# A change to a kernel

A Trainium2 kernel in Tile for eight cores. Each change is traced through the code before it is run; then its result is given, and at the end why.

## The inputs

From the reference program:

~~~python
kernel_name = 'mk_early_fusion_d2_tok_img256_r4_f450c7'
~~~

The reference program's inputs, by name, type and shape, before any split over the cores:

~~~text
x: bfloat16 [8, 64, 128, 64]
txt: bfloat16 [8, 32, 64]
L0_tok_W: bfloat16 [64, 1152]
L0_attn_w_qkv: bfloat16 [64, 192]
L0_attn_b_qkv: bfloat16 [192]
L0_attn_w_out: bfloat16 [64, 64]
L0_attn_b_out: bfloat16 [64]
L0_ffn_gate_w: bfloat16 [64, 16]
L0_ffn_gate_b: bfloat16 [16]
L0_ffn_w1: bfloat16 [16, 64, 128]
L0_ffn_b1: bfloat16 [16, 128]
L0_ffn_w2: bfloat16 [16, 128, 64]
L0_ffn_b2: bfloat16 [16, 64]
L0_ffn_gamma: bfloat16 [64]
L0_ffn_beta: bfloat16 [64]
L1_attn_E: bfloat16 [64, 256]
L1_attn_Dx: bfloat16 [256, 64]
L1_attn_Dy: bfloat16 [256, 64]
L1_ffn_Wg: bfloat16 [8, 64]
L1_ffn_bg: bfloat16 [8]
L1_ffn_W1: bfloat16 [8, 256, 64]
L1_ffn_b1: bfloat16 [8, 256]
L1_ffn_W2: bfloat16 [8, 64, 256]
L1_ffn_b2: bfloat16 [8, 64]
~~~

## The kernel

This version passes the check below.

~~~python
import numpy as np
import ml_dtypes
from concourse import mybir
import concourse.bass as bass
F32 = mybir.dt.float32
BF16 = mybir.dt.bfloat16
ACT = mybir.ActivationFunctionType
ALU = mybir.AluOpType
EPS = 1e-5
T = 1056
NT = 9
SAFE = 87.5
def input_shard_spec():
    b8 = (("core_a", "core_b", "hbm"), None, None)
    return {"x": b8 + (None,), "txt": b8}
def kernel(tc, ins, outs):
    nc = tc.nc
    out = outs[0]
    bfnp = ml_dtypes.bfloat16
    t = np.arange(16)[None, :]
    f = np.arange(9)[:, None]
    dft = np.concatenate([np.cos(2 * np.pi * t * f / 16) / 4, -np.sin(2 * np.pi * t * f / 16) / 4], 0)
    hi = dft.astype(bfnp).astype(np.float32)
    lo = (dft - hi)
    dft2 = np.concatenate([hi, lo], 0)
    dft2 = dft2.reshape(36, 2, 2, 4).transpose(0, 2, 1, 3).reshape(36, 16).astype(bfnp)
    s_ = np.arange(128)[:, None]
    tau = np.arange(256)[None, :]
    m0 = np.where(tau > s_, 0.97 ** (np.maximum(tau - 1 - s_, 0).astype(np.float64)), 0.0).astype(bfnp)
    c_dft = nc.inline_tensor(np.ascontiguousarray(dft2), name="c_dft")
    c_mask = nc.inline_tensor(np.ascontiguousarray(m0), name="c_mask")
    dct = np.broadcast_to(0.97 ** np.arange(256, dtype=np.float64), (128, 256)).astype(bfnp)
    dcs = (0.97 ** (255 - np.arange(256, dtype=np.float64))).reshape(2, 128).T.astype(np.float32)
    c_dct = nc.inline_tensor(np.ascontiguousarray(dct), name="c_dct")
    c_dcs = nc.inline_tensor(np.ascontiguousarray(dcs), name="c_dcs")
    c_idf = nc.inline_tensor(np.eye(128, dtype=np.float32), name="c_idf")
    c_idb = nc.inline_tensor(np.eye(128).astype(bfnp), name="c_idb")
    c_cen = nc.inline_tensor((np.eye(64) - 1.0 / 64).astype(bfnp), name="c_cen")
    from contextlib import ExitStack
    with ExitStack() as es:
        cp = es.enter_context(tc.tile_pool(name="const", bufs=1))
        wp = es.enter_context(tc.tile_pool(name="work", bufs=2))
        pp = es.enter_context(tc.tile_pool(name="pexp", bufs=3))
        ps = es.enter_context(tc.tile_pool(name="ps", bufs=2, space=bass.MemoryType.PSUM))
        dp = es.enter_context(tc.tile_pool(name="dram", bufs=1, space=bass.MemoryType.DRAM))
        def wk(shape, dt=F32):
            tag = "wk"
            if tail_mode[0]:
                wk_ctr[0] += 1
                tag = ("wk", "sc", "wk", "sc", "wk", "O")[wk_ctr[0] % 6]
            n = {"wk": 3, "sc": 2, "O": 1}[tag]
            p = ps.tile(shape, dt, tag=tag, name=tag, bufs=n)
            used = slots[tag]
            if cur[0] and len(used) >= n:
                cur[0].t = max(cur[0].t, touch.get(used[-n], 0.0) + LAT)
            used.append(p[:].tensor.name)
            return p
        tail_mode = [False]
        wk_ctr = [0]
        slots = {"wk": [], "sc": [], "O": []}
        touch = {}
        cur = [None]
        def scp(shape=(128, 2, 512), dt=F32):
            return ps.tile(list(shape), dt, tag="sc", name="sc", bufs=2)
        nc.scalar.preload_act_table_set("natural_log_exp_and_others")
        x = ins["x"]
        wl = cp.tile([36, 64, 64], BF16, name="wl")
        wsrc = ins["L0_tok_W"].rearrange("o (r c) -> r o c", c=64)
        nc.sync.dma_start(out=wl[0:18], in_=wsrc)
        nc.scalar.dma_start(out=wl[18:36], in_=wsrc)
        dftt = cp.tile([36, 16], BF16, name="dftt")
        nc.gpsimd.dma_start(out=dftt[:], in_=c_dft[:, :])
        X = cp.tile([128, 17, 4, 64], BF16, name="X")
        xs = x[0].rearrange("c (s tp j) v -> tp c s (j v)", tp=2, j=4)
        for q in range(2):
            for tp in range(2):
                eng = nc.sync if tp == 0 else nc.scalar
                eng.dma_start(out=X[tp * 64:(tp + 1) * 64, q * 8:(q + 1) * 8].rearrange("p s j v -> p s (j v)"), in_=xs[tp, :, q * 8:(q + 1) * 8])
        for tp in range(2):
            nc.gpsimd.dma_start(out=X[tp * 64:(tp + 1) * 64, 16], in_=x[0, :, 127:128, :].to_broadcast([64, 4, 64]))
        idf = cp.tile([128, 128], F32, name="idf")
        nc.gpsimd.dma_start(out=idf[:], in_=c_idf[:, :])
        idb = cp.tile([128, 128], BF16, name="idb")
        nc.sync.dma_start(out=idb[:], in_=c_idb[:, :])
        wqkv = cp.tile([65, 192], BF16, name="wqkv")
        nc.sync.dma_start(out=wqkv[0:64], in_=ins["L0_attn_w_qkv"][:, :])
        nc.sync.dma_start(out=wqkv[64:65], in_=ins["L0_attn_b_qkv"][None, :])
        txb = cp.tile([32, 64], BF16, name="txb")
        nc.sync.dma_start(out=txb[:], in_=ins["txt"][0])
        wo = cp.tile([65, 64], BF16, name="wo")
        nc.sync.dma_start(out=wo[0:64], in_=ins["L0_attn_w_out"][:, :])
        nc.sync.dma_start(out=wo[64:65], in_=ins["L0_attn_b_out"][None, :])
        gw0 = cp.tile([65, 16], BF16, name="gw0")
        nc.sync.dma_start(out=gw0[0:64], in_=ins["L0_ffn_gate_w"][:, :])
        nc.sync.dma_start(out=gw0[64:65], in_=ins["L0_ffn_gate_b"][None, :])
        w1a = cp.tile([128, 16, 128], BF16, name="w1a")
        nc.vector.memset(w1a[64:128], 0.0)
        nc.gpsimd.dma_start(out=w1a[0:64], in_=ins["L0_ffn_w1"].rearrange("e h f -> h e f"))
        nc.gpsimd.dma_start(out=w1a[64:65], in_=ins["L0_ffn_b1"][None, :, :])
        w2a = cp.tile([128, 16, 64], BF16, name="w2a")
        nc.gpsimd.dma_start(out=w2a[:], in_=ins["L0_ffn_w2"].rearrange("e f h -> f e h"))
        b2a = cp.tile([16, 64], BF16, name="b2a")
        nc.sync.dma_start(out=b2a[:], in_=ins["L0_ffn_b2"][:, :])
        gb = cp.tile([128, 2, 64], BF16, name="gb")
        nc.sync.dma_start(out=gb[:, 0], in_=ins["L0_ffn_gamma"][:].partition_broadcast(128))
        nc.sync.dma_start(out=gb[:, 1], in_=ins["L0_ffn_beta"][:].partition_broadcast(128))
        Er = cp.tile([64, 256], BF16, name="Er")
        nc.sync.dma_start(out=Er[:], in_=ins["L1_attn_E"][:, :])
        cen = cp.tile([64, 64], BF16, name="cen")
        nc.sync.dma_start(out=cen[:], in_=c_cen[:, :])
        Dr = cp.tile([128, 4, 64], BF16, name="Dr")
        nc.gpsimd.dma_start(out=Dr[:, 0:2], in_=ins["L1_attn_Dx"].rearrange("(k p) d -> p k d", p=128))
        nc.gpsimd.dma_start(out=Dr[:, 2:4], in_=ins["L1_attn_Dy"].rearrange("(k p) d -> p k d", p=128))
        mask = cp.tile([128, 256], BF16, name="mask")
        nc.sync.dma_start(out=mask[:], in_=c_mask[:, :])
        dct = cp.tile([128, 256], BF16, name="dct")
        nc.sync.dma_start(out=dct[:], in_=c_dct[:, :])
        dcs = cp.tile([128, 2], F32, name="dcs")
        nc.sync.dma_start(out=dcs[:], in_=c_dcs[:, :])
        wgr = cp.tile([8, 64], BF16, name="wgr")
        nc.sync.dma_start(out=wgr[:], in_=ins["L1_ffn_Wg"][:, :])
        gw1 = cp.tile([65, 8], BF16, name="gw1")
        nc.sync.dma_start(out=gw1[64:65], in_=ins["L1_ffn_bg"][None, :])
        W1r = cp.tile([128, 16, 64], BF16, name="W1r")
        nc.gpsimd.dma_start(out=W1r[:], in_=ins["L1_ffn_W1"].rearrange("e (k p) d -> p (e k) d", p=128))
        W2r = cp.tile([64, 8, 256], BF16, name="W2r")
        nc.gpsimd.dma_start(out=W2r[:], in_=ins["L1_ffn_W2"].rearrange("e d h -> d e h"))
        w1b = cp.tile([128, 16, 128], BF16, name="w1b")
        nc.vector.memset(w1b[64:128], 0.0)
        nc.sync.dma_start(out=w1b[64:65], in_=ins["L1_ffn_b1"].rearrange("e (k p) -> (e k) p", p=128)[None, :, :])
        b2b = cp.tile([8, 64], BF16, name="b2b")
        nc.sync.dma_start(out=b2b[:], in_=ins["L1_ffn_b2"][:, :])
        epst = cp.tile([128, 4], F32, name="epst")
        nc.vector.memset(epst[:, 0:1], EPS)
        nc.vector.memset(epst[:, 1:2], EPS * EPS)
        onesb = cp.tile([128, 128], BF16, name="onesb")
        nc.vector.memset(onesb[:], 1.0)
        o64 = cp.tile([64, 1], BF16, name="o64")
        nc.vector.memset(o64[:], 1.0 / 64)
        epsr = cp.tile([128, 256], F32, name="epsr")
        nc.gpsimd.memset(epsr[:], 1e-12)
        x1T = cp.tile([104, T], BF16, name="x1T")
        nc.vector.memset(x1T[64:104], 0.0)
        nc.vector.memset(x1T[64:65], 1.0)
        qM = [cp.tile([128, 2, 4, 256], BF16, name="qM%d" % i) for i in range(2)]
        for i in range(2):
            nc.vector.memset(qM[i][:], 0.0)
        negh = cp.tile([128, NT], F32, name="negh")
        nc.vector.memset(negh[:], -0.5)
        ring = [cp.tile([128, 256], BF16, name="ring%d" % i) for i in range(6)]
        for r_ in ring:
            nc.gpsimd.memset(r_[64:128], 0.0)
            nc.gpsimd.memset(r_[64:65], 1.0)
        rings = list(ring)
        pw = wk([128, 64, 8])
        for o in range(64):
            for tp in range(2):
                nc.tensor.matmul(pw[tp * 64:(tp + 1) * 64, o, :], lhsT=wl[:, o, :], rhs=dftt[:, tp * 8:(tp + 1) * 8], start=True, stop=True, skip_group_check=True)
        weff = cp.tile([128, 8, 64], BF16, name="weff")
        pwv = pw[:].rearrange("p o k -> p k o")
        nc.vector.tensor_copy(weff[:, 0:4], pwv[:, 0:4])
        nc.scalar.copy(weff[:, 4:8], pwv[:, 4:8])
        h = cp.tile([128, NT, 64], F32, name="h")
        emb = cp.tile([128, 32, 16], F32, name="emb")
        for vh in range(2):
            pe = wk([128, 16, 16])
            for k in range(8):
                s, jj = k // 4, k % 4
                for g in range(2):
                    v0 = g * 32 + vh * 16
                    nc.tensor.matmul(pe[g * 64:(g + 1) * 64], lhsT=weff[:, k, :], rhs=X[:, s:s + 16, jj, v0:v0 + 16], start=(k == 0), stop=(k == 7), skip_group_check=True)
            (nc.scalar.copy if vh else nc.vector.tensor_copy)(emb[:, vh * 16:(vh + 1) * 16].rearrange("p v n -> p n v"), pe[:])
        pes = [scp([128, 4, 64]) for g in range(2)]
        for g in range(2):
            for r in range(4):
                nc.tensor.transpose(pes[g][:, r], emb[g * 64:(g + 1) * 64, r * 8:(r + 1) * 8, :].rearrange("p v n -> p (v n)"), idf[g * 64:(g + 1) * 64, g * 64:(g + 1) * 64])
        nc.vector.memset(h[:, 8], 0.0)
        nc.vector.tensor_copy(h[0:32, 8], txb[:])
        wqp = cp.tile([104, 2, 2, 4, 32], BF16, name="wqp")
        nc.vector.memset(wqp[:], 0.0)
        nc.vector.memset(wqp[64:65, 1, :, :, 8:9], 1.0)
        nc.vector.tensor_copy(wqp[96:104, 0, :, :, 8], idb[96:104, 96:104].rearrange("p (h g) -> p h g", h=2))
        for a in range(2):
            nc.vector.tensor_copy(wqp[0:65, a, :, :, 0:8], wqkv[:, a * 64:(a + 1) * 64].rearrange("p (h g d) -> p h g d", h=2, g=4))
        vA = cp.tile([128, 8, 8, 9], BF16, name="vA")
        nc.gpsimd.memset(vA[:], 1.0)
        vX = cp.tile([128, 2, 4, 9], BF16, name="vX")
        nc.gpsimd.memset(vX[:], 0.0)
        kX = cp.tile([128, 2, 128], BF16, name="kX")
        nc.gpsimd.memset(kX[:], 0.0)
        for g in range(4):
            nc.gpsimd.memset(vX[32 * g:32 * g + 32, :, g, 8:9], 1.0)
        wsq = cp.tile([65, 128], BF16, name="wsq")
        nc.vector.tensor_tensor(wsq[:], wqkv[:, 0:128], wqkv[:, 0:128], ALU.mult)
        pb = wk([1, 128])
        nc.tensor.matmul(pb[:], lhsT=onesb[0:65, 0:1], rhs=wsq[:], start=True, stop=True)
        fb = cp.tile([1, 18], F32, name="fb")
        nc.vector.tensor_reduce(out=fb[:, 0:16], in_=pb[:].rearrange("p (h d) -> p h d", d=8), axis=mybir.AxisListType.X, op=ALU.add)
        nc.vector.tensor_tensor(fb[:, 0:8], fb[:, 0:8], fb[:, 8:16], ALU.mult)
        nc.vector.tensor_reduce(out=fb[:, 16:17], in_=fb[:, 0:8], axis=mybir.AxisListType.X, op=ALU.max)
        flag = cp.tile([1, 1], mybir.dt.int32, name="flag")
        nc.vector.tensor_scalar(flag[:], fb[:, 16:17], SAFE, None, ALU.is_gt)
        fv = nc.values_load(flag[0:1, 0:1], engines=(mybir.EngineType.PE, mybir.EngineType.DVE), min_val=0, max_val=1)
        def rsq(dst, src, bias):
            P = src.shape[0]
            nc.scalar.activation(dst, src, ACT.Ln, bias=bias[0:P])
            nc.scalar.activation(dst, dst, ACT.Exp, scale=-0.5)
        def rsq_pool(dst, src, eps):
            P, n = src.shape[0], src.shape[1]
            nc.gpsimd.tensor_scalar(dst, src, eps, 1.0, ALU.add, ALU.mult)
            nc.gpsimd.tensor_tensor(dst, dst, negh[0:P, 0:n], ALU.pow)
        def stats(src, P, nt, nm):
            st = wp.tile([128, NT, 6], F32, name="st" + nm)
            mv = wp.tile([128, NT, 2], F32, name="mv" + nm, bufs=4)
            for i in range(nt):
                nc.vector.bn_stats(st[0:P, i], src[0:P, i])
                nc.vector.bn_aggr(mv[0:P, i], st[0:P, i])
            return mv
        def ln(src, P, nt, nm, act=False, dt=BF16):
            mv = stats(src, P, nt, nm)
            r = wp.tile([128, NT], F32, name="r" + nm, bufs=4)
            if act:
                rsq(r[0:P, 0:nt], mv[0:P, 0:nt, 1], epst[:, 0:1])
            else:
                rsq_pool(r[0:P, 0:nt], mv[0:P, 0:nt, 1], EPS)
            o = wp.tile([128, NT, 64], dt, name="ln" + nm)
            for i in range(nt):
                (nc.vector if act or i == 0 else nc.gpsimd).tensor_scalar(o[0:P, i], src[0:P, i], mv[0:P, i, 0:1], r[0:P, i:i + 1], ALU.subtract, ALU.mult)
            return o, mv, r
        def to_T(src, P, nt, dst, D=64, eng=None):
            for i0 in range(0, nt, 4):
                n = min(4, nt - i0)
                p = wk([128, 1024], BF16)
                for i in range(n):
                    nc.tensor.transpose(p[0:D, i * P:(i + 1) * P], src[0:P, i0 + i], idb[0:P, 0:P])
                (eng or nc.vector.tensor_copy)(dst[:, i0 * P:(i0 + n) * P], p[0:D, 0:n * P])
        x1 = cp.tile([128, NT, 64], BF16, name="x1")
        rr = {}
        for src, i0, n, P in ((h[:, 8:9], 8, 1, 32), (pes[0], 0, 4, 128), (pes[1], 4, 4, 128)):
            mv = stats(src, P, n, "1_%d" % i0)
            r = wp.tile([128, NT], F32, name="r1_%d" % i0)
            rsq(r[0:P, 0:n], mv[0:P, 0:n, 1], epst[:, 0:1])
            if i0 == 4:
                nm = wp.tile([128, NT], F32, name="nm_%d" % i0)
                nc.vector.scalar_tensor_tensor(nm[0:P, 0:n], mv[0:P, 0:n, 0], -1.0, r[0:P, 0:n], ALU.mult, ALU.mult)
                for i in range(n):
                    nc.scalar.activation(x1[0:P, i0 + i], src[0:P, i], ACT.Identity, bias=nm[0:P, i:i + 1], scale=r[0:P, i:i + 1])
            else:
                for i in range(n):
                    nc.vector.tensor_scalar(x1[0:P, i0 + i], src[0:P, i], mv[0:P, i, 0:1], r[0:P, i:i + 1], ALU.subtract, ALU.mult)
        nc.scalar.copy(h[:, 0:4], pes[0][:])
        nc.scalar.copy(h[:, 4:8], pes[1][:])
        def x1_T(i0, n, P):
            to_T(x1[:, i0:i0 + n], P, n, x1T[0:64, i0 * 128:i0 * 128 + n * P])
        qT = cp.tile([128, 2, T], BF16, name="qT")
        kT = cp.tile([128, 2, T], BF16, name="kT")
        def project(a, hf, c0, n, eng):
            p = wk([128, 512])
            nc.tensor.matmul(p[:, 0:n], lhsT=wqp[:, a, hf].rearrange("p g d -> p (g d)"), rhs=x1T[:, c0:c0 + n], start=True, stop=True)
            eng((qT, kT)[a][:, hf, c0:c0 + n], p[:, 0:n])
        with tc.If(fv > 0):
            for i0, n, P in ((8, 1, 32), (0, 4, 128), (4, 4, 128)):
                x1_T(i0, n, P)
            for a in range(2):
                for hf in range(2):
                    for c0, n in ((0, 512), (512, 512), (1024, 32)):
                        project(a, hf, c0, n, nc.vector.tensor_copy)
            for it in range(NT):
                P = min(128, T - it * 128)
                cs = slice(it * 128, it * 128 + P)
                M = wp.tile([128, 8], F32, name="Mx", bufs=1)
                for hf in range(2):
                    for g in range(4):
                        sl = slice(32 * g, 32 * g + 8)
                        p = scp((128, 1024))
                        p2 = wk([128, 32])
                        for ci in range(2):
                            nc.tensor.matmul(p[0:P, ci * 512:(ci + 1) * 512], lhsT=qT[sl, hf, cs], rhs=kT[sl, hf, ci * 512:(ci + 1) * 512], start=True, stop=True)
                        nc.tensor.matmul(p2[0:P], lhsT=qT[sl, hf, cs], rhs=kT[sl, hf, 1024:1056], start=True, stop=True)
                        m1 = wp.tile([128, 2], F32, name="m1")
                        nc.vector.tensor_reduce(out=m1[0:P, 0:1], in_=p[0:P], axis=mybir.AxisListType.X, op=ALU.max)
                        nc.vector.tensor_reduce(out=m1[0:P, 1:2], in_=p2[0:P], axis=mybir.AxisListType.X, op=ALU.max)
                        nc.vector.tensor_scalar(M[0:P, hf * 4 + g:hf * 4 + g + 1], m1[0:P, 0:1], m1[0:P, 1:2], -1.0, ALU.max, ALU.mult)
                p2 = wk([128, 128])
                nc.tensor.transpose(p2[0:8, 0:P], M[0:P], idf[0:P, 0:P])
                nc.vector.tensor_copy(x1T[96:104, cs], p2[0:8, 0:P])
        for i0, n, P in ((0, 4, 128), (4, 4, 128), (8, 1, 32)):
            x1_T(i0, n, P)
        AC, VC = nc.scalar.copy, nc.vector.tensor_copy
        project(1, 0, 0, 512, AC)
        p = wk([128, 2, 256])
        for hf in range(2):
            nc.tensor.matmul(p[:, hf], lhsT=wqp[:, 0, hf].rearrange("p g d -> p (g d)"), rhs=x1T[:, 0:256], start=True, stop=True, skip_group_check=True)
        nc.vector.tensor_copy(qT[:, :, 0:256], p[:])
        project(1, 0, 512, 512, AC)
        def vproj(half):
            p = wk([128, 4, 64])
            for i in range(4):
                m = half * 4 + i
                nc.tensor.matmul(p[:, i], lhsT=x1T[0:65, m * 128:(m + 1) * 128], rhs=wqkv[:, 128:192], start=True, stop=True, skip_group_check=True)
            nc.vector.tensor_copy(vA[:, half * 4:half * 4 + 4, :, 0:8].rearrange("p m h d -> p (m h) d"), p[:].rearrange("p m (h d) -> p (m h) d", d=8))
        def late_qkv():
            vproj(0)
            project(1, 1, 0, 512, VC)
            vproj(1)
            project(1, 1, 512, 512, VC)
            p = wk([128, 2, 2, 32])
            for a, dst in ((1, kT), (0, qT)):
                for hf in range(2):
                    nc.tensor.matmul(p[:, a, hf], lhsT=wqp[:, a, hf].rearrange("p g d -> p (g d)"), rhs=x1T[:, 1024:1056], start=True, stop=True, skip_group_check=True)
            nc.vector.tensor_copy(kT[:, :, 1024:1056], p[:, 1])
            nc.vector.tensor_copy(qT[:, :, 1024:1056], p[:, 0])
            for g in range(4):
                sl = slice(32 * g, 32 * g + 32)
                (nc.vector if g % 2 else nc.gpsimd).tensor_copy(kX[sl, :, 32 * g:32 * g + 32], kT[sl, :, 1024:1056])
            xrep = cp.tile([65, 4, 32], BF16, name="xrep")
            nc.gpsimd.tensor_copy(xrep[:], x1T[0:65, None, 1024:1056].to_broadcast([65, 4, 32]))
            p = wk([128, 64])
            nc.tensor.matmul(p[:], lhsT=xrep[:].rearrange("p a b -> p (a b)"), rhs=wqkv[:, 128:192], start=True, stop=True)
            for g in range(4):
                sl = slice(32 * g, 32 * g + 32)
                nc.vector.tensor_copy(vX[sl, :, g, 0:8], p[sl].rearrange("p (h g d) -> p h g d", h=2, g=4)[:, :, g])
        class Chain:
            def __init__(self, t, gen, prio):
                self.t, self.gen, self.prio, self.eng = t, gen, prio, None
        cur[0] = Chain(0.0, None, 0)
        chains = []
        clk = {"P": 0.0, "V": 0.0, "S": 0.0, "G": 0.0}
        COST = {"P": (0.022, 0.00046), "V": (0.07, 0.00104), "S": (0.07, 0.00083), "G": (0.13, 0.0014)}
        LAT = 0.25
        class Meter:
            def __init__(self, eng, key):
                self.eng, self.key = eng, key
            def __getattr__(self, name):
                fn, key = getattr(self.eng, name), self.key
                def run(*a, **k):
                    o = k["out"] if "out" in k else a[0]
                    c = cur[0]
                    t = max(c.t + (LAT if c.eng not in (None, key) else 0.0), clk[key])
                    c.t = clk[key] = t + cost(key, o)
                    c.eng = key
                    for ap in list(a) + list(k.values()):
                        if isinstance(ap, bass.AP):
                            touch[ap.tensor.name] = c.t
                    return fn(*a, **k)
                return run
        def cost(key, o):
            n = 1
            for d in o.shape[1:]:
                n *= d
            return COST[key][0] + COST[key][1] * n * (TAIL_P if key == "P" and tail_mode[0] else 1.0)
        VE, SE, GE, TE = Meter(nc.vector, "V"), Meter(nc.scalar, "S"), Meter(nc.gpsimd, "G"), Meter(nc.tensor, "P")
        from contextlib import contextmanager
        @contextmanager
        def side():
            c = cur[0]
            t, e = c.t, c.eng
            yield
            c.t, c.eng = t, e
        def spawn(gen, prio, dt=0.0):
            chains.append(Chain(cur[0].t + dt, gen, prio))
        def lighter(n):
            a = max(cur[0].t, clk["S"]) + COST["S"][0] + COST["S"][1] * n + (0.0 if tail_mode[0] else ACT_BIAS)
            v = max(cur[0].t, clk["V"]) + COST["V"][0] + COST["V"][1] * n
            return SE if a < v else VE
        ACT_BIAS = 0.5
        TAIL_P = 2.0
        def relu(dst, src, n):
            if lighter(n) is SE:
                SE.activation(dst, src, ACT.Relu)
            else:
                VE.tensor_scalar(dst, src, 0.0, None, ALU.max)
        def pcopy(dst, src, n=256):
            e = lighter(n)
            (e.copy if e is SE else e.tensor_copy)(dst, src)
        WAIT = "wait"
        DT = cp.tile([64, 4, 128], BF16, name="DT")
        ET = cp.tile([128, 2, 64], BF16, name="ET")
        w2b = cp.tile([128, 16, 64], BF16, name="w2b")
        def prep_weights():
            def wtr(dst, src, P, M, n):
                i = 0
                while i < n:
                    c = min(n - i, 1024 // P, 8)
                    p = wk([128, 1024], BF16)
                    for j in range(c):
                        TE.transpose(p[0:M, j * P:(j + 1) * P], src(i + j), idb[0:P, 0:P])
                    VE.tensor_copy(dst(i, c), p[0:M, 0:c * P])
                    i += c
                    yield
            for c0, n in ((256, 512), (768, 256)):
                for hf in range(2):
                    project(0, hf, c0, n, VE.tensor_copy)
                    yield
            cur[0].prio = 2
            yield from wtr(lambda i, c: DT[:, i:i + c].rearrange("p a b -> p (a b)"), lambda i: Dr[:, i], 128, 64, 4)
            p = wk([128, 2, 64])
            for i in range(2):
                TE.matmul(p[:, i], lhsT=Er[:, i * 128:(i + 1) * 128], rhs=cen[:], start=True, stop=True, skip_group_check=True)
            VE.tensor_copy(ET[:], p[:])
            yield
            yield from wtr(lambda i, c: gw1[0:64, :], lambda i: wgr[:], 8, 64, 1)
            yield from wtr(lambda i, c: w1b[0:64, i:i + c].rearrange("p a b -> p (a b)"), lambda i: W1r[:, i], 128, 64, 16)
            yield from wtr(lambda i, c: w2b[:, i:i + c].rearrange("p a b -> p (a b)"), lambda i: W2r[:, i // 2, (i % 2) * 128:(i % 2 + 1) * 128], 64, 128, 16)
        blocks = [(256 * b, 128, 2, 2 * b) for b in range(4)] + [(1024, 32, 1, 8)]
        TXT = 4
        ATT_ORDER = (0, 1, TXT, 2, 3)
        STEP_US = 1.1
        UNIT_US = 1.2
        B_ACT = ()
        TAIL_ACT = (0, 1, 2, 3)
        TAIL_F = 0.7
        class Att:
            pass
        allitems = [(hf, jt) for hf in range(2) for jt in range(8)]
        qctr = [0]
        def att_prep(bi):
            A = Att()
            A.bi = bi
            t0, P, nt, m0_ = blocks[bi]
            N = P * nt
            A.qm = qM[qctr[0] % 2]
            qctr[0] += 1
            for g in range(4):
                sl = slice(32 * g, 32 * g + 32)
                o, i = A.qm[sl, :, g, 0:N], qT[sl, :, t0:t0 + N]
                if qctr[0] == 1:
                    (VE.tensor_copy, VE.tensor_copy, VE.tensor_copy, GE.tensor_copy)[g](o, i)
                else:
                    GE.tensor_copy(o, i)
            per = 1024 // (4 * N)
            A.steps = [allitems[i0:i0 + per] for i0 in range(0, 16, per)] + [None]
            A.scs = {}
            A.pe = {}
            A.O = None
            return A
        def att_scores(A, st):
            t0, P, nt, m0_ = blocks[A.bi]
            N = P * nt
            sc = scp((128, 1024))
            A.scs[st] = sc
            if True:
                if A.steps[st] is None:
                    for hf in range(2):
                        TE.matmul(sc[:, hf * 512:hf * 512 + N], lhsT=kX[:, hf, :], rhs=qT[:, hf, t0:t0 + N], start=True, stop=True, skip_group_check=True)
                    return
                for ii, (hf, jt) in enumerate(A.steps[st]):
                    gs = 2 if N == 256 else 4
                    for g in range(0, 4, gs):
                        c0 = (ii * 4 + g) * N
                        TE.matmul(sc[:, c0:c0 + gs * N], lhsT=kT[:, hf, jt * 128:(jt + 1) * 128], rhs=A.qm[:, hf, g:g + gs, 0:N], start=True, stop=True, skip_group_check=True)
        def att_exp(A, st):
            t0, P, nt, m0_ = blocks[A.bi]
            N = P * nt
            sc = A.scs.pop(st)
            pe_ = pp.tile([128, 1024], BF16, name="pe_")
            A.pe[st] = pe_
            if A.steps[st] is None:
                pv = pe_[:].rearrange("p (a b) -> p a b", a=2)[:, :, 0:N]
                SE.activation(pv, sc[:].rearrange("p (a b) -> p a b", a=2)[:, :, 0:N], ACT.Exp, scale=0.125)
            else:
                SE.activation(pe_[:], sc[:], ACT.Exp, scale=0.125)
        def att_av(A, st):
            t0, P, nt, m0_ = blocks[A.bi]
            N = P * nt
            if A.O is None:
                A.O = ps.tile([128, nt, 8, 9], F32, tag="O", name="O", bufs=1)
                A.first = True
            def av(o, l, r):
                TE.matmul(o, lhsT=l, rhs=r, start=A.first, stop=False, skip_group_check=True)
                A.first = False
            pe_ = A.pe.pop(st)
            if A.steps[st] is None:
                pv = pe_[:].rearrange("p (a b) -> p a b", a=2)[:, :, 0:N]
                for hf in range(2):
                    for it in range(nt):
                        av(A.O[0:P, it, hf * 4:hf * 4 + 4, :], pv[:, hf, it * P:(it + 1) * P], vX[:, hf])
            else:
                for ii, (hf, jt) in enumerate(A.steps[st]):
                    for g in range(4):
                        for it in range(nt):
                            c0 = (ii * 4 + g) * N + it * P
                            av(A.O[0:P, it, hf * 4 + g, :], pe_[:, c0:c0 + P], vA[:, jt, hf * 4 + g, :])
        def att_norm(A):
            t0, P, nt, m0_ = blocks[A.bi]
            rec = wp.tile([128, nt * 8], F32, name="rec")
            Of = A.O[:].rearrange("p n h d -> p (n h) d")
            VE.reciprocal(rec[0:P], Of[0:P, :, 8])
            A.ao = wp.tile([128, nt, 64], BF16, name="ao", bufs=4)
            VE.tensor_tensor(A.ao[0:P].rearrange("p n (h d) -> p (n h) d", d=8), Of[0:P, :, 0:8], rec[0:P, :, None].to_broadcast([P, nt * 8, 8]), ALU.mult)
        def att_proj(A):
            t0, P, nt, m0_ = blocks[A.bi]
            N = P * nt
            while not rings:
                yield WAIT
            aoT = rings.pop(0)
            sc = wk([128, 512])
            pT = sc[:, 0:256].bitcast(BF16)
            p = sc[:, 256:256 + nt * 64].rearrange("p (n d) -> p n d", d=64)
            for i in range(nt):
                TE.transpose(pT[0:64, i * P:(i + 1) * P], A.ao[0:P, i], idb[0:P, 0:P])
            VE.tensor_copy(aoT[0:64, 0:N], pT[0:64, 0:N])
            yield
            for it in range(nt):
                TE.matmul(p[0:P, it], lhsT=aoT[0:65, it * P:(it + 1) * P], rhs=wo[:], start=True, stop=True, skip_group_check=True)
            rings.append(aoT)
            hb = h[0:P, m0_:m0_ + nt]
            VE.tensor_tensor(hb, hb, p[0:P], ALU.add)
        scr_ctr = [0]
        def tposes(src, P, nt, D=64):
            p = wk([128, 1024], BF16)
            for i in range(nt):
                TE.transpose(p[0:D, i * P:(i + 1) * P], src[0:P, i], idb[0:P, 0:P])
            return p[0:D, 0:nt * P]
        def gate(xT, P, nt, gw, E, nm, tail, res):
            N = P * nt
            p = wk([128, nt, E])
            for it in range(nt):
                TE.matmul(p[0:P, it], lhsT=xT[0:65, it * P:(it + 1) * P], rhs=gw[:], start=True, stop=True, skip_group_check=True)
            lg = wp.tile([128, nt, E], F32, name="lg" + nm, bufs=4)
            VE.tensor_copy(lg[0:P], p[0:P])
            mx = wp.tile([128, nt, 8], F32, name="mx" + nm, bufs=4)
            for it in range(nt):
                VE.max(mx[0:P, it], lg[0:P, it])
            d = wp.tile([128, nt, E], F32, name="d" + nm, bufs=4)
            VE.tensor_tensor(d[0:P], lg[0:P], mx[0:P, :, 0:1].to_broadcast([P, nt, E]), ALU.subtract)
            yield
            SE.activation(d[0:P], d[0:P], ACT.Exp)
            c = wp.tile([128, nt, E], BF16, name="c" + nm, bufs=4)
            for it in range(nt):
                VE.scalar_tensor_tensor(c[0:P, it], lg[0:P, it], mx[0:P, it, 1:2], d[0:P, it], ALU.is_ge, ALU.mult)
            rs = wp.tile([128, nt], F32, name="rs" + nm, bufs=4)
            VE.tensor_reduce(out=rs[0:P], in_=c[0:P], axis=mybir.AxisListType.X, op=ALU.add)
            VE.reciprocal(rs[0:P], rs[0:P])
            res.append((c, rs, cur[0].t))
        ffns = [0]
        FFN_MAX = 3
        def cur_prio():
            return cur[0].prio
        def ffn(xT, P, nt, gw, w1, w2, b2, kpe, nm, tail):
            N = P * nt
            E = 16 // kpe
            while ffns[0] >= FFN_MAX:
                yield WAIT
            ffns[0] += 1
            res = []
            spawn(gate(xT, P, nt, gw, E, nm, tail, res), cur_prio() - 0.5)
            hs = wp.tile([128, 16, N], BF16, name="hs%d" % N, bufs=3)
            last = cur[0].t
            for i0 in range(0, 16, 2):
                p = wk([128, 2, 256])
                for j in range(2):
                    TE.matmul(p[:, j, 0:N], lhsT=w1[:, i0 + j], rhs=xT[:, 0:N], start=True, stop=True, skip_group_check=True)
                with side():
                    relu(hs[:, i0:i0 + 2], p[:, :, 0:N], 2 * N)
                    last = cur[0].t
                yield
            while not res:
                yield WAIT
            rings.append(xT)
            c, rs, tg = res[0]
            with side():
                cur[0].t = max(cur[0].t, tg)
                cT = wp.tile([E, N], BF16, name="cT%s%d" % (nm, N), bufs=3)
                pcopy(cT[:], tposes(c, P, nt, E))
            cur[0].t = max(cur[0].t, last + LAT)
            yield
            prs = []
            for it in range(nt):
                for e0 in range(0, E, 8):
                    yp = wk([128, 8, 64])
                    for e in range(8):
                        for kk in range(kpe):
                            i = (e0 + e) * kpe + kk
                            TE.matmul(yp[0:P, e], lhsT=hs[:, i, it * P:(it + 1) * P], rhs=w2[:, i], start=(kk == 0), stop=(kk == kpe - 1), skip_group_check=True)
                    pr = wp.tile([128, 8, 64], BF16, name="pr", bufs=8)
                    with side():
                        VE.tensor_tensor(pr[0:P], yp[0:P], c[0:P, it, e0:e0 + 8, None].to_broadcast([P, 8, 64]), ALU.mult)
                        last = cur[0].t
                    prs.append((it, pr))
                    yield
            cur[0].t = max(cur[0].t, last + LAT)
            yield
            ffns[0] -= 1
            A = wk([128, nt, 64])
            for it in range(nt):
                TE.matmul(A[0:P, it], lhsT=cT[:, it * P:(it + 1) * P], rhs=b2[:], start=(it == 0), stop=False, skip_group_check=True)
            for ii, (it, pr) in enumerate(prs):
                for e in range(8):
                    TE.matmul(A[0:P, it], lhsT=idb[0:P, 0:P], rhs=pr[0:P, e], start=False, stop=(ii == len(prs) - 1 and e == 7), skip_group_check=True)
            return A, rs
        def ln_steps(src, P, nt, nm, tail, dt=BF16):
            mv = stats(src, P, nt, nm)
            r = wp.tile([128, NT], F32, name="r" + nm, bufs=4)
            if tail_mode[0]:
                yield
                rsq(r[0:P, 0:nt], mv[0:P, 0:nt, 1], epst[:, 0:1])
                yield
            else:
                rsq_pool(r[0:P, 0:nt], mv[0:P, 0:nt, 1], EPS)
                yield
            o = wp.tile([128, nt, 64], dt, name="ln" + nm, bufs=4)
            for i in range(nt):
                VE.tensor_scalar(o[0:P, i], src[0:P, i], mv[0:P, i, 0:1], r[0:P, i:i + 1], ALU.subtract, ALU.mult)
            return o, mv, r
        def stage_ffn0(bi, tail):
            t0, P, nt, m0_ = blocks[bi]
            N = P * nt
            hb = h[:, m0_:m0_ + nt]
            x2, _, _ = yield from ln_steps(hb, P, nt, "2", tail)
            with side():
                GE.tensor_tensor(hb[0:P], hb[0:P], gb[0:P, 1:2].to_broadcast([P, nt, 64]), ALU.add)
            while not rings:
                yield WAIT
            x2T = rings.pop(0)
            pcopy(x2T[0:64, 0:N], tposes(x2, P, nt))
            yield
            A, rs = yield from ffn(x2T, P, nt, gw0, w1a, w2a, b2a, 1, "a", tail)
            y = wp.tile([128, nt, 64], F32, name="y", bufs=4)
            for it in range(nt):
                VE.scalar_tensor_tensor(y[0:P, it], A[0:P, it], rs[0:P, it:it + 1], x2[0:P, it], ALU.mult, ALU.add)
            yield
            yn, _, _ = yield from ln_steps(y, P, nt, "y", tail, dt=F32)
            VE.tensor_tensor(yn[0:P, 0:nt], yn[0:P, 0:nt], gb[0:P, 0:1].to_broadcast([P, nt, 64]), ALU.mult)
            VE.tensor_tensor(hb[0:P], hb[0:P], yn[0:P, 0:nt], ALU.add)
            yield
        xT = cp.tile([128, 2, T], BF16, name="xT")
        R = cp.tile([128, T + 1], F32, name="R")
        VE.memset(R[:, 0:1], 0.0)
        Sf = cp.tile([128, 2, 64], F32, name="Sf")
        l1_scan = [0]
        l1_state = [0]
        def stage_l1(bi, tail):
            t0, P, nt, m0_ = blocks[bi]
            N = P * nt
            hb = h[:, m0_:m0_ + nt]
            while l1_state[0] < bi - 1:
                yield WAIT
            v, mv, r = yield from ln_steps(hb, P, nt, "v", tail)
            vT = wp.tile([64, 256], BF16, name="vT", bufs=4)
            pcopy(vT[:, 0:N], tposes(v, P, nt))
            with side():
                r2 = wp.tile([128, NT], F32, name="rr2", bufs=4)
                GE.tensor_tensor(r2[0:P, 0:nt], r[0:P, 0:nt], r[0:P, 0:nt], ALU.mult)
                GE.tensor_tensor(r2[0:P, 0:nt], r2[0:P, 0:nt], mv[0:P, 0:nt, 1], ALU.mult)
                rsq_pool(r2[0:P, 0:nt], r2[0:P, 0:nt], EPS)
                lnv = wp.tile([128, nt, 64], BF16, name="lvv", bufs=4)
                lnd = wp.tile([128, nt, 64], BF16, name="lnd", bufs=4)
                for it in range(nt):
                    GE.tensor_scalar(lnv[0:P, it], v[0:P, it], r2[0:P, it:it + 1], 1.0, ALU.mult, ALU.mult)
                    if bi != TXT:
                        GE.tensor_scalar(lnd[0:P, it], v[0:P, it], r2[0:P, it:it + 1], dcs[0:P, it:it + 1], ALU.mult, ALU.mult)
            yield
            pu = wk([128, 2, 256])
            for k in range(2):
                TE.matmul(pu[:, k, 0:N], lhsT=DT[:, k], rhs=vT[:, 0:N], start=True, stop=True, skip_group_check=True)
            yield
            u = wp.tile([128, 2, 256], BF16, name="u", bufs=3)
            relu(u[:, :, 0:N], pu[:, :, 0:N], 2 * N)
            yield
            while l1_scan[0] != bi:
                yield WAIT
            pU = wk([128, 256])
            for k in range(2):
                TE.matmul(pU[:, 0:N], lhsT=onesb[:], rhs=u[:, k, 0:N], start=(k == 0), stop=(k == 1))
            VE.tensor_tensor_scan(R[:, t0 + 1:t0 + 1 + N], pU[:, 0:N], epsr[:, 0:N], R[:, t0:t0 + 1], ALU.max, ALU.min)
            d = wp.tile([128, 256], F32, name="dd")
            VE.scalar_tensor_tensor(d[:, 0:N], R[:, t0:t0 + N], 0.97e12, pU[:, 0:N], ALU.mult, ALU.add)
            VE.tensor_scalar(d[:, 0:N], d[:, 0:N], 1e-12, None, ALU.max)
            yield
            SE.activation(d[:, 0:N], d[:, 0:N], ACT.Ln)
            bb = wp.tile([128, 256], F32, name="bb")
            SE.activation(bb[:, 0:N], d[:, 0:N], ACT.Exp, scale=-1.0)
            yield
            a = wp.tile([128, 256], F32, name="aa")
            with side():
                GE.tensor_scalar(a[:, 0:N], bb[:, 0:N], 0.97, 1.0, ALU.mult, ALU.mult)
            bu = wp.tile([128, 2, 256], F32, name="bu")
            VE.tensor_tensor(bu[:, :, 0:N], u[:, :, 0:N], bb[:, None, 0:N].to_broadcast([128, 2, N]), ALU.mult)
            for k in range(2):
                init = 0.0 if t0 == 0 else xT[:, k, t0 - 1:t0]
                VE.tensor_tensor_scan(xT[:, k, t0:t0 + N], a[:, 0:N], bu[:, k, 0:N], init, ALU.mult, ALU.add)
            l1_scan[0] += 1
            xd = wp.tile([128, 2, 256], BF16, name="xd")
            with side():
              if bi:
                GE.tensor_tensor(xd[:, :, 0:N], xT[:, :, t0:t0 + N], dct[:, None, 0:N].to_broadcast([128, 2, N]), ALU.mult)
            yield
            Pms = []
            for s in range(nt):
                off = s * 128
                Gs = wk([128, 256])
                for k in range(2):
                    TE.matmul(Gs[0:P, off:N], lhsT=xT[:, k, t0 + off:t0 + off + P], rhs=xT[:, k, t0 + off:t0 + N], start=(k == 0), stop=(k == 1))
                Pm = wp.tile([128, 256], BF16, name="Pm%d" % s, bufs=3)
                VE.tensor_tensor(Pm[0:P, off:N], Gs[0:P, off:N], mask[0:P, 0:N - off], ALU.mult)
                Pms.append(Pm)
            while l1_state[0] != bi:
                yield WAIT
            if bi:
                Sb = wp.tile([128, 2, 64], BF16, name="Sb")
                with side():
                    GE.tensor_copy(Sb[:], Sf[:])
            yield
            As = wk([64, 256])
            if bi:
                for k in range(2):
                    TE.matmul(As[:, 0:N], lhsT=Sb[:, k], rhs=xd[:, k, 0:N], start=(k == 0), stop=False, skip_group_check=True)
            for s in range(nt):
                off = s * 128
                TE.matmul(As[:, off:N], lhsT=lnv[0:P, s], rhs=Pms[s][0:P, off:N], start=(s == 0 and bi == 0), stop=(s == nt - 1), skip_group_check=True)
            aT = wp.tile([64, 256], BF16, name="aT", bufs=4)
            pcopy(aT[:, 0:N], As[:, 0:N])
            yield
            sq = wp.tile([64, 256], BF16, name="sq", bufs=4)
            with side():
              GE.tensor_tensor(sq[:, 0:N], aT[:, 0:N], aT[:, 0:N], ALU.mult)
            py = wk([128, 2, 256])
            for k in range(2):
                TE.matmul(py[:, k, 0:N], lhsT=DT[:, 2 + k], rhs=aT[:, 0:N], start=True, stop=True, skip_group_check=True)
            yy = wp.tile([128, 2, 256], BF16, name="yy")
            VE.scalar_tensor_tensor(yy[:, :, 0:N], py[:, :, 0:N], 0.0, xT[:, :, t0:t0 + N], ALU.max, ALU.mult)
            if bi != TXT:
                xk = wk([128, nt, 2, 128], BF16)
                for it in range(nt):
                    for k in range(2):
                        TE.transpose(xk[:, it, k], xT[:, k, t0 + it * 128:t0 + (it + 1) * 128], idb[:])
                yield
                xs_ = wp.tile([128, nt, 2, 128], BF16, name="xs_")
                pcopy(xs_[:], xk[:], 512)
            yield
            pq = wk([128, nt, 66])
            for it in range(nt):
                TE.matmul(pq[0:P, it, 64:65], lhsT=sq[:, it * P:(it + 1) * P], rhs=o64[:], start=True, stop=True, skip_group_check=True)
                for k in range(2):
                    TE.matmul(pq[0:P, it, 0:64], lhsT=yy[:, k, it * P:(it + 1) * P], rhs=ET[:, k], start=(k == 0), stop=(k == 1), skip_group_check=True)
            mw = stats(pq[:, :, 0:64], P, nt, "w")
            rw = wp.tile([128, NT], F32, name="rw", bufs=4)
            VE.scalar_tensor_tensor(rw[0:P, 0:nt], pq[0:P, :, 64], EPS, mw[0:P, 0:nt, 1], ALU.mult, ALU.add)
            if bi != TXT:
                dS = wk([128, 2, 64])
                for k in range(2):
                    for it in range(nt):
                        TE.matmul(dS[:, k], lhsT=xs_[:, it, k], rhs=lnd[:, it], start=(it == 0), stop=(it == nt - 1), skip_group_check=True)
                if bi == 0:
                    VE.tensor_copy(Sf[:], dS[:])
                else:
                    VE.scalar_tensor_tensor(Sf[:], Sf[:], float(0.97 ** 256), dS[:], ALU.mult, ALU.add)
            l1_state[0] += 1
            if tail_mode[0]:
                yield
                rsq(rw[0:P, 0:nt], rw[0:P, 0:nt], epst[:, 1:2])
                yield
            else:
                rsq_pool(rw[0:P, 0:nt], rw[0:P, 0:nt], EPS * EPS)
                yield
            for it in range(nt):
                VE.scalar_tensor_tensor(hb[0:P, it], pq[0:P, it, 0:64], rw[0:P, it:it + 1], hb[0:P, it], ALU.mult, ALU.add)
            yield
        def stage_ffn1(bi, tail):
            t0, P, nt, m0_ = blocks[bi]
            N = P * nt
            hb = h[:, m0_:m0_ + nt]
            x3, _, _ = yield from ln_steps(hb, P, nt, "3", tail)
            while not rings:
                yield WAIT
            x3T = rings.pop(0)
            pcopy(x3T[0:64, 0:N], tposes(x3, P, nt))
            yield
            A, rs = yield from ffn(x3T, P, nt, gw1, w1b, w2b, b2b, 2, "b", tail)
            ob = cp.tile([P, nt, 64], BF16, name="ob%d" % m0_)
            for it in range(nt):
                VE.scalar_tensor_tensor(ob[:, it], A[0:P, it], rs[0:P, it:it + 1], hb[0:P, it], ALU.mult, ALU.add)
            yield
            ev = evs[bi]
            cc.remote_dma_broadcast_einops(ev[:], ob[:], remote_sem=cc.sems[bi], repeat="R p n d -> S p R n d")
            cc.wait_inc(cc.sems[bi], 16, acquire=[ev[:]])
            for it in range(nt):
                nc.sync.dma_start(out=out[:, t0 + it * P:t0 + (it + 1) * P, :].rearrange("r p d -> p r d"), in_=ev[:, :, it])
        def rest(A):
            bi = A.bi
            yield from att_proj(A)
            cur[0].prio = PRIO[bi]
            yield
            yield from stage_ffn0(bi, False)
            yield from stage_l1(bi, False)
            cur[0].prio = PRIO[bi] + 1.5
            yield from stage_ffn1(bi, False)
        PRIO = {0: 2, 1: 3, TXT: 6, 2: 4, 3: 5}
        evs = [cp.tile([b[1], 8, b[2], 64], BF16, name="ev%d" % i) for i, b in enumerate(blocks)]
        with tc.collective(replica_groups=[list(range(8))], shared_outs=[e[:] for e in evs], sems=5) as cc:
            def attn_seq():
                seq = []
                atts = {}
                for bi in ATT_ORDER:
                    seq += [(bi, st) for st in range(3 if bi == TXT else 17)]
                done, ex = {}, {}
                me = cur[0]
                def scores(i):
                    if i < len(seq):
                        bi, st = seq[i]
                        if bi not in atts:
                            atts[bi] = att_prep(bi)
                        att_scores(atts[bi], st)
                        done[i] = me.t
                def expo(i):
                    if i < len(seq):
                        bi, st = seq[i]
                        me.t = done[i]
                        att_exp(atts[bi], st)
                        ex[i] = me.t
                scores(0)
                scores(1)
                late_qkv()
                expo(0)
                yield
                for i, (bi, st) in enumerate(seq):
                    A = atts[bi]
                    expo(i + 1)
                    if st == 8 or (st == 1 and bi == TXT):
                        k = ATT_ORDER.index(bi) + 1
                        if k < len(ATT_ORDER):
                            with side():
                                atts[ATT_ORDER[k]] = att_prep(ATT_ORDER[k])
                    me.t = ex[i]
                    scores(i + 2)
                    me.t = ex[i]
                    att_av(A, st)
                    if st == len(A.steps) - 1:
                        att_norm(A)
                        if bi == ATT_ORDER[-1]:
                            tail_mode[0] = True
                        spawn(rest(A), 1)
                    me.t = ex.get(i + 1, me.t)
                    yield
            chains.append(Chain(3.0, prep_weights(), -1))
            chains.append(Chain(0.0, attn_seq(), 0))
            with tc.manual_schedule(engines={mybir.EngineType.PE, mybir.EngineType.Activation}):
                while chains:
                    now = max(min(c.t for c in chains), clk["P"])
                    c = min((c for c in chains if c.t <= now), key=lambda c: (c.prio, c.t))
                    cur[0] = c
                    v_ = next(c.gen, "end")
                    if v_ == "end":
                        chains.remove(c)
                    elif v_ == WAIT:
                        others = [o.t for o in chains if o is not c]
                        c.t = max(c.t, min(others)) + 0.1
                        c.eng = None
                print("CLK", clk)
~~~

## The check

Each version is built for the chip and then run in the instruction-level simulator with its race detector on. The run must end, and the outputs must be finite and agree with the reference within bounds. A version can fail by a data race, a semaphore race, a deadlock, NaN or inf, wrong values, a read of memory that it has not written, or a refusal by the build. The simulator fills memory that was never written with NaN and refuses most reads of bytes that still belong to an earlier tile. Tile gives a tile its slot at its first write; tiles of one tag take their slots in the order in which the code first writes them, while other ready work may be reordered; a deadlock over slots is found when the kernel is built.

## Change 1, to the kernel above

~~~diff
--- before.py
+++ after.py
@@ -53,6 +53,7 @@
             used = slots[tag]
             if cur[0] and len(used) >= n:
                 cur[0].t = max(cur[0].t, touch.get(used[-n], 0.0) + LAT)
+                cur[0].eng = None
             used.append(p[:].tensor.name)
             return p
         tail_mode = [False]
@@ -327,7 +328,7 @@
         chains = []
         clk = {"P": 0.0, "V": 0.0, "S": 0.0, "G": 0.0}
         COST = {"P": (0.022, 0.00046), "V": (0.07, 0.00104), "S": (0.07, 0.00083), "G": (0.13, 0.0014)}
-        LAT = 0.25
+        LAT = 0.2
         class Meter:
             def __init__(self, eng, key):
                 self.eng, self.key = eng, key
@@ -336,14 +337,30 @@
                 def run(*a, **k):
                     o = k["out"] if "out" in k else a[0]
                     c = cur[0]
-                    t = max(c.t + (LAT if c.eng not in (None, key) else 0.0), clk[key])
-                    c.t = clk[key] = t + cost(key, o)
+                    t = c.t + (LAT if c.eng not in (None, key) else 0.0)
+                    c.t = book(key, t, cost(key, o))
                     c.eng = key
                     for ap in list(a) + list(k.values()):
                         if isinstance(ap, bass.AP):
                             touch[ap.tensor.name] = c.t
                     return fn(*a, **k)
                 return run
+        busy = {"V": [], "G": []}
+        def book(key, t, d):
+            if key not in busy:
+                clk[key] = max(t, clk[key]) + d
+                return clk[key]
+            iv = busy[key]
+            i = len(iv)
+            while i and iv[i - 1][1] > t:
+                i -= 1
+            while i < len(iv) and iv[i][0] < t + d:
+                t = max(t, iv[i][1])
+                i += 1
+            iv.insert(i, (t, t + d))
+            del iv[:-60]
+            clk[key] = max(clk[key], t + d)
+            return t + d
         def cost(key, o):
             n = 1
             for d in o.shape[1:]:
@@ -364,7 +381,7 @@
             v = max(cur[0].t, clk["V"]) + COST["V"][0] + COST["V"][1] * n
             return SE if a < v else VE
         ACT_BIAS = 0.5
-        TAIL_P = 2.0
+        TAIL_P = 1.7
         def relu(dst, src, n):
             if lighter(n) is SE:
                 SE.activation(dst, src, ACT.Relu)
@@ -374,6 +391,13 @@
             e = lighter(n)
             (e.copy if e is SE else e.tensor_copy)(dst, src)
         WAIT = "wait"
+        def ready(c):
+            if c.prio <= 0:
+                return c.t
+            tag = ("wk", "sc", "wk", "sc", "wk", "O")[(wk_ctr[0] + 1) % 6] if tail_mode[0] else "wk"
+            n = {"wk": 3, "sc": 2, "O": 1}[tag]
+            used = slots[tag]
+            return max(c.t, touch.get(used[-n], 0.0) + LAT) if len(used) >= n else c.t
         DT = cp.tile([64, 4, 128], BF16, name="DT")
         ET = cp.tile([128, 2, 64], BF16, name="ET")
         w2b = cp.tile([128, 16, 64], BF16, name="w2b")
@@ -654,7 +678,6 @@
             pu = wk([128, 2, 256])
             for k in range(2):
                 TE.matmul(pu[:, k, 0:N], lhsT=DT[:, k], rhs=vT[:, 0:N], start=True, stop=True, skip_group_check=True)
-            yield
             u = wp.tile([128, 2, 256], BF16, name="u", bufs=3)
             relu(u[:, :, 0:N], pu[:, :, 0:N], 2 * N)
             yield
@@ -725,7 +748,6 @@
                 for it in range(nt):
                     for k in range(2):
                         TE.transpose(xk[:, it, k], xT[:, k, t0 + it * 128:t0 + (it + 1) * 128], idb[:])
-                yield
                 xs_ = wp.tile([128, nt, 2, 128], BF16, name="xs_")
                 pcopy(xs_[:], xk[:], 512)
             yield
@@ -837,8 +859,8 @@
             chains.append(Chain(0.0, attn_seq(), 0))
             with tc.manual_schedule(engines={mybir.EngineType.PE, mybir.EngineType.Activation}):
                 while chains:
-                    now = max(min(c.t for c in chains), clk["P"])
-                    c = min((c for c in chains if c.t <= now), key=lambda c: (c.prio, c.t))
+                    now = max(min(ready(c) for c in chains), clk["P"])
+                    c = min((c for c in chains if ready(c) <= now), key=lambda c: (c.prio, c.t))
                     cur[0] = c
                     v_ = next(c.gen, "end")
                     if v_ == "end":
~~~

### Trace

1. Hunks in order.
- `wk` gains `cur[0].eng = None` in its reuse branch: a bookkeeping field only.
- `LAT` 0.25 to 0.2; `TAIL_P` 2.0 to 1.7: numbers of the Python clock.
- `Meter.run` calls a new `book`, with interval lists `busy` for V and G.
- New `ready(c)`, reading `wk_ctr`, `slots`, `touch`, `tail_mode`.
- One `yield` removed after the `pu` matmuls and one after the `xk` transposes, both PSUM tiles from `wk`.
- The main loop picks chains by `ready(c)` instead of `c.t`.
No shape, bank, DMA or semaphore line is edited. What moves is above all the emission order on PE and Activation (`manual_schedule`), and the engine that `lighter` picks.

2. Do the new names exist when used? `book`, `busy` and `cost` are closures of `kernel`. The first Meter call, `VE.memset(R[:, 0:1], 0.0)`, comes after all three. `ready` runs only in the loop. `cur[0].eng` is set under `if cur[0] and ...`, so the early `pw = wk(...)`, with `cur[0]` None, skips it. Closed by that guard.

3. Does `book` return a sound time? For P and S it is `max(t, clk[key]) + d`, as before. For V with list [(1,2),(3,4)], t=2.2, d=0.5: i falls to 1, since 2 > 2.2 is false; iv[1][0]=3 < 2.7 is false; insert (2.2, 2.7) at 1. With d=1 it moves to t=4. An empty list skips both loops. Only the estimate changes; real order on VectorE is still Tile's, with its semaphores.

4. Can the loop spin or find no chain? `now` is at least the minimum of `ready`, so the filter is never empty. A WAIT chain gains 0.1 or more of `t` each trip, so it passes `now` after finitely many trips and another chain is chosen. A floor F from `touch` applies alike to every positive-priority chain; with now = F the waiter soon has t > F. `min(others)` on an empty list would need a lone waiting chain. The waits concern rings, `ffns`, `res` and the L1 counters, all advanced by another live chain. Python terminates.

5. Could a reader be emitted before its writer? `prep_weights` fills `qT[:, :, 256:1024]`, `DT`, `ET`, `gw1`, `w1b`, `w2b`. It starts at 3.0 with priority -1, and `ready` returns plain `c.t` there, so its four projection steps beat attention. Block 1's `att_prep` comes at `st == 8` of block 0. A step takes roughly 1 us, so about 9 us against four steps of at most about 1 us each after 3.0. V bookings now come no later. At priority 2 about seven steps remain, and no rival with `wk` exists until `rest` of block 0 is spawned after 17 attention steps. `stage_l1` comes after its FFN. Margin is large on both reads. TXT columns come from `late_qkv` before the first loop trip.

6. Removed yields. `pu` is now read by `relu` in the same step: PE write, then ACT or V read, in emission order. `xk` likewise with `pcopy`. Previously another chain could take later slots on PE, and emit ACT work, before these readers. Now neither tile is held over a yield, which removes slot cycles. `xs_` is still written before the `dS` matmuls. Operands: PSUM sources into SBUF bf16 on V or ACT, as `pcopy` and `relu` already used; the Trainium skill's PSUM page lets both engines read PSUM in any dtype at element alignment. Relu and copy need no new table set.

7. Which PSUM tiles still cross a yield? First, `sc` in `att_proj`: its upper half is written by PE after the yield. If, between, before the tail, a new `wk` tile finds all three slots held, and each holder's later PE work stands behind its first write on PE: deadlock. Can the new picker do that? After `VE.tensor_copy(aoT...)`, touch[sc] equals the chain's `c.t`. Suppose others take a, then b; then `used[-3]` is `sc`, and every rival has ready ≥ touch[sc]+0.2. At that moment the proj chain is ready too and has priority 1, below every other positive one (a gate is at least 1.5). It runs first. The old picker had no such floor.

8. A hole remains: a rival step with two allocations (`Gs` twice; `py` and `xk`; `pq` and `dS`) begun when only one other tile has followed `sc`. Its second allocation would be the third after `sc`, and would wait only if the other two slots were still held too. It requires both a one-allocation step and a two-allocation step inside the copy's gap, about 0.2+0.07+0.27 us plus any V queue. `book` can only shorten that queue, and attention at priority 0 pushes clk["P"] by around a microsecond per step, past `c.t`. The same hole existed in the old order, with wider gaps. Not excluded by a line, but less likely than before.

9. Second, `pq` in the tail: `rsq` on ACT follows a yield, the releasing V op a second one. A cycle needs six allocations (the rotation has six slots) plus an ACT reader between. Block 3 runs L1 at 5; block 2's FFN is at 5.5, TXT at 6, block 3's FFN at 6.5. Thus the holder of `pq` normally outranks its rivals: block 3 over 5.5, TXT over 6.5. TXT against a late block 2 FFN would be the bad pairing, but TXT waits for `l1_state` 4, which block 3 sets in its own `stage_l1`, some 17 attention steps later than block 2. The sixth allocation also meets the floor touch[pq]+LAT. Before the tail, `rsq_pool` uses GpSimd, whose order is not manual, so no such cycle.

10. `pr` has 8 buffers, and a layer-0 FFN of 128-row tiles holds 4 until its A matmuls. Three FFNs in the product phase could want 12, and a ninth stalled V write could hold the PSUM slot that A needs. The lowest-number chain keeps PE whenever it is ready, so it drains its A matmuls before a third fills four; the unchanged `FFN_MAX` bounds it at three. `hs` has 3 buffers for 3 FFNs. The L1 tiles `dd`, `bb`, `aa` and `bu`, with two buffers each, are serialised by `l1_scan`, and `l1_state[0] < bi - 1` lets two blocks in.

11. Values and races: the scan order stays 0..4 by `l1_scan` and `l1_state`; `hb` updates stay in one chain's order per block. Each broadcast uses its own `cc.sems[bi]` and `ev`, and all cores emit one identical program. Choosing another engine for `relu` or a copy keeps the arithmetic.

12. Weighing: no certain fault. The single live danger is a slot cycle at build, from the new PE/ACT order, through `sc` of `att_proj` or `pq` in the tail. The riskiest access is the second half of `sc`, guarded by `max(c.t, touch.get(used[-n], 0.0) + LAT)` with priority 1. The changes narrow these windows, so a pass is forecast, with deadlock second.

Verdict before the run: it passes the check (chance of passing: 77 in 100).

### Result

The version passed the check.

## Why change 1 passed

A near version deadlocked:

~~~text
concourse.bass_interp.DeadlockException: Deadlock detected!
Tile ln2_2600 (needed by I-2601, InstTensorScalarPtr from kernel.py::346) is waiting for a slot of tag 'ln2' (without tag= or offset=, a tile's tag is its name) of pool 'work' (bufs=4); all of that tag's slots are held by ln2_1680, ln2_2450, ln2_2465, ln2_2523.
If the tiles on a line above must be live at the same time, raise bufs= for their tag or give some of them another tag.
Core 0, ins I-2603, InstTensorTensor from kernel.py::346 deadlocked waiting for instruction I-2601, InstTensorScalarPtr from kernel.py::346 to complete in instruction I-2603
[cut]
~~~

From that version to this one:

~~~diff
--- before.py
+++ after.py
@@ -861,5 +861,5 @@
                 while chains:
                     now = max(min(ready(c) for c in chains), clk["P"])
-                    c = min((c for c in chains if ready(c) <= now), key=lambda c: (c.prio > 0, c.t))
+                    c = min((c for c in chains if ready(c) <= now), key=lambda c: (c.prio, c.t))
                     cur[0] = c
                     v_ = next(c.gen, "end")
~~~

The weakest place is the lifetime of `x2`. `ln_steps` gives `"ln" + nm` four buffers, and `stage_ffn0` runs for five blocks. Each block writes its `x2` before `while not rings` and before the `FFN_MAX` wait, so neither wait limits the claims. It lets go only when `y` is formed from `x2` and the FFN's `A`.

PE and Activation keep their emission order. A fifth `x2` is safe only if an earlier block's `A` matmuls are emitted before the fifth block's transposes. `key=lambda c: (c.prio, c.t)` favours that: among chains ready by `now`, block 0 at `PRIO` 2 goes before 3, 4, 5 and TXT at 6, so the first-layer FFNs tend to drain in that order, TXT's last although `ATT_ORDER` puts it third.

The near version's key, `(c.prio > 0, c.t)`, treats every positive priority as equal and advances the blocks by time. Its message shows the result: `ln2_2600`, written by I-2601, waits while `ln2_1680`, `ln2_2450`, `ln2_2465` and `ln2_2523` hold all four slots. Only `stage_ffn0` passes "2", so these are the five blocks' `x2`. The rest of the cycle is cut; likely the fifth block's PE transposes stand ahead of the matmuls whose `A` would free a slot. The rule comes from the code and the message. The build found it, so nothing reached a chip.

The trace in hindsight. Step 12's "The single live danger", through `sc` or `pq`, is too narrow: the `ln2` slots were another. On `ln2`, step 10 came nearest: "The lowest-number chain keeps PE whenever it is ready, so it drains its A matmuls" is the protecting mechanism, but it was applied to `pr`. The step listed `pr`, `hs` and four two-buffer L1 tiles and never counted `ln2`, four buffers against five blocks, which is where the near version locked. That draining in time was a judgement from priorities; step 8's "less likely than before" was a judgement too, from gaps on the Python clock.

Step 9 left out the gate chains: block 2's second FFN spawns its gate at 5.5 - 0.5 = 5, level with block 3's L1.

The pass settles that this emission order closes no cycle through `sc`, `pq` or `pr`. Other orders were not run, apart from the near version's and that of the kernel before the change.

To carry over. When a change touches the key that picks the next chain under a manual PE and Activation order, count for every tag the tiles that all chains can claim before the matmuls that free one, including tiles written ahead of the ring and FFN waits. Here four `ln2` slots serve five blocks only because the key favours blocks of lower `PRIO`.
